# A change to a kernel

A Trainium2 kernel in raw Bass. Each change is traced through the code before it is run; then its result is given, and at the end why.

## The inputs

From the reference program:

~~~python
kernel_name = 'mk_xattn_ffn_d2_seqx_r8_266f6f'
~~~

The reference program's inputs, by name, type and shape:

~~~text
x: float32 [16, 56, 512]
ctx_4096: float32 [16, 1500, 512]
L0_xattn_conv_w: float32 [1, 2, 7]
L0_xattn_bn_gamma: float32 [1]
L0_xattn_bn_beta: float32 [1]
L0_ffn_router_w: float32 [512, 16]
L0_ffn_router_b: float32 [16]
L0_ffn_router_bias: float32 [16]
L0_ffn_ew1: float32 [16, 512, 128]
L0_ffn_eb1: float32 [16, 128]
L0_ffn_ew2: float32 [16, 512, 128]
L0_ffn_eb2: float32 [16, 128]
L0_ffn_ew3: float32 [16, 128, 512]
L0_ffn_eb3: float32 [16, 512]
L0_ffn_sw1: float32 [512, 256]
L0_ffn_sb1: float32 [256]
L0_ffn_sw2: float32 [512, 256]
L0_ffn_sb2: float32 [256]
L0_ffn_sw3: float32 [256, 512]
L0_ffn_sb3: float32 [512]
L1_xattn_Wq: float32 [512, 512]
L1_xattn_bq: float32 [512]
L1_xattn_Wk: float32 [512, 512]
L1_xattn_bk: float32 [512]
L1_ffn_W_base: float32 [512, 512]
L1_ffn_b_base: float32 [512]
L1_ffn_W_gate: float32 [8, 512]
L1_ffn_W_thr: float32 [512]
L1_ffn_b_thr: float32 [1]
L1_ffn_A_w: float32 [8, 16, 512]
L1_ffn_B_w: float32 [8, 512, 16]
~~~

## The kernel

This version passes the check below. Parts that the changes do not touch are left out, as marked.

~~~python
from contextlib import ExitStack
import concourse.bass as bass
from concourse import mybir
F32 = mybir.dt.float32
F32R = mybir.dt.float32r
I32 = mybir.dt.int32
BF16 = mybir.dt.bfloat16
ALU = mybir.AluOpType
ACT = mybir.ActivationFunctionType
AX = mybir.AxisListType
P = 128
BIG = 3.4028235e38
EPS = 1e-5
class Chain:
    def __init__(self, eng, sem, base=0):
        self.eng, self.sem, self.base, self.n = eng, sem, base, 0
    def step(self, ins):
        self.n += 1
        return ins.then_inc(self.sem, 1)
    def settle(self):
        self.eng.wait_ge(self.sem, self.base + self.n)
    def link(self, ins):
        self.step(ins)
        self.settle()
def bass_xattn_ffn_layers(nc, A, out):
    x_dram, ctx_dram = A["x"], A["ctx_4096"]
    B, C, D = x_dram.shape
    S = ctx_dram.shape[1]
    KD = D // P
    SP = 125
    SJ = S // SP
    SG = SJ // 4
    GW = 4 * SP
    R = 64
    T = B // 2
    TOK = B * R
    TOPK = 34
    NS = 40
    E, INTER = A["L0_ffn_ew1"].shape[0], A["L0_ffn_ew1"].shape[2]
    ES = E + 2
    GR = 4
    E1, RK = A["L1_ffn_A_w"].shape[0], A["L1_ffn_A_w"].shape[1]
    SCALE = float(D) ** -0.5
    ctx = ExitStack()
    with ctx:
        def sb(name, shape, dt=F32):
            return ctx.enter_context(nc.sbuf_tensor(name, shape, dt))
        def sem(name):
            return ctx.enter_context(nc.semaphore(name))
        PS = [ctx.enter_context(nc.psum_tensor(f"bank{i}", [P, 512], F32)) for i in range(3, 8)]
        PS3 = ctx.enter_context(nc.psum_tensor("banks012", [P, 3, 512], F32))
        bank = [PS3[:, 0, :], PS3[:, 1, :], PS3[:, 2, :]] + [t[:, :] for t in PS]
# ... lines 53 to 71 left out
        FT = work[:, 0:4 * 2 * GW].rearrange("p (s a n) -> p s a n", s=4, a=2)
# ... lines 73 to 134 left out
        STEPS = KD * SG
        with nc.sbuf_tensor("slots123", [P, 3 * SJ * D], F32) as slots123:
# ... lines 137 to 139 left out
        with ExitStack() as parts:
            def split_parts(name, width):
                return [parts.enter_context(nc.sbuf_tensor(f"{name}_{part}", [P, width], F32R)) for part in ("high", "low")]
# ... lines 143 to 151 left out
        h_parts = [a[:, :] for a in h2]
        names = """bf_ready searched rows_loaded sums_done partial_ready counts_done cmp_done dve_s pool_sel sel_ready flag_ready fb_tp_done fb_evac dve_fb dve_red pool_cr pool_over full_ready fsum_done fb_done wait_over act_over zeroed bias_loaded x_loaded const_loaded w_loaded ctx_loaded tp_done tp_evac ctxT_free
            ln_var ln_root ln_ready lnT_done lnT_evac pre_done pre_evac ph1 conv_in bn_a bn_b bn_c sig_in sig_out
            attT delta_ready delta_done delta_added router_done gates_ready gateT_done gateT_evac
            y0_done y_added wexp_loaded wexp_used h_done silu_done hT_ready y_done dve_ln dve_p1 dve_conv
# ... lines 157 to 164 left out
        def pairs_hw(t):
            return pair2[:, t * P:(t + 1) * P]
        block = ctx.enter_context(nc.Block())
        @block.sync
        def _(sp):
            sp.wait_ge(s["zeroed"], 1)
            for j in range(2):
                sp.dma_start(xnat[R * j:R * j + C, :, :],
# ... lines 173 to 177 left out
            def ctx_load(b, p):
                sp.dma_start(slot[p][0:SP], ctx_dram[b].rearrange("(j p) d -> p j d", p=SP)).then_inc(ctx_loaded[p], 16)
# ... lines 180 to 194 left out
            def load(dst, src):
                sp.dma_start(dst, src).then_inc(s["rows_loaded"], 16)
# ... lines 197 to 203 left out
            def expert_load(n, sl, e=None, h=None):
                if not (isinstance(n, int) and n < 2):
                    sp.wait_ge(s["w_split"], n - 1)
                if h is None:
                    w1, w2, w3d = A["L0_ffn_ew1"][e], A["L0_ffn_ew2"][e], A["L0_ffn_ew3"][e]
                else:
                    c = slice(h * INTER, (h + 1) * INTER)
                    w1, w2, w3d = A["L0_ffn_sw1"][:, c], A["L0_ffn_sw2"][:, c], A["L0_ffn_sw3"][c, :]
                sp.dma_start(w12[sl][:, 0], w1.rearrange("(k p) n -> p k n", p=P)).then_inc(wexp_loaded[sl], 16)
                sp.dma_start(w12[sl][:, 1], w2.rearrange("(k p) n -> p k n", p=P)).then_inc(wexp_loaded[sl], 16)
                sp.dma_start(w3[sl], w3d).then_inc(wexp_loaded[sl], 16)
            sp.wait_ge(s["pre_evac"], PRE_ACT)
            for m, v in enumerate((A["L0_ffn_sb3"], A["L1_ffn_b_base"])):
                sp.dma_start(bias_bc[:, m, :], v.rearrange("(a n) -> a n", a=1).broadcast_to([P, D])).then_inc(s["bias_loaded"], 16)
            for h in range(2):
                expert_load(h, h, h=h)
            with sp.Fori(0, E // 2) as i:
                for p in range(2):
                    expert_load(2 * i + p + 2, p, e=2 * i + p)
            sp.wait_ge(s["conv_in"], 1)
            def cslot_load(b, n, h):
                src = ctx_dram[b].rearrange("(j p) d -> p j d", p=SP)
                j = slice(h * SJ // 2, (h + 1) * SJ // 2)
                sp.dma_start(slot[n][0:SP, j], src[:, j]).then_inc(cslot_loaded[n], 16)
            for n in range(4):
                if n == 1:
                    sp.wait_ge(s["experts_done"], 1)
                for h in range(2):
                    cslot_load(n, n, h)
            with sp.Fori(0, T // 2 - 1) as i:
                for p in range(2):
                    for h in range(2):
                        sp.wait_ge(s[("o_half", "o_done")[h]], 2 * i + p + 1 + 2 * h)
                        for a in range(2):
                            cslot_load(4 * i + 2 * p + a + 4, 2 * p + a, h)
            for t in range(T):
                sp.wait_ge(s["fin_added"], t + 1)
                for j in range(2):
                    sp.dma_start(out[2 * t + j], xnat[R * j:R * j + C, t, :]).then_inc(s["stored"], 16)
            sp.wait_ge(s["stored"], 32 * T)
        @block.gpsimd
        def _(pool):
            pool.memset(xnat[:, :, :], 0.0).then_inc(s["zeroed"], 1)
            pool.memset(ones[:, :], 1.0).then_inc(s["zeroed"], 1)
            pool.memset(cpad[:, :, :], 0.0).then_inc(s["zeroed"], 1)
            pool.wait_ge(s["lnT_evac"], T)
            pool.memset(crucial, 0.0).then_inc(s["zeroed"], 1)
            pool.sem_inc(s["pool_sel"], 2)
            pool.wait_ge(s["zeroed"], 4)
            def split(b, p):
                pool.wait_ge(s["sel_ready"], b + 1)
                pool.sem_inc(s["pool_over"], 1)
                cols = bass.ds(b * R, C)
                pool.tensor_tensor(crucial[:, :, cols], sel[p][:, :, :], xnT[:, :, cols], ALU.mult).then_inc(s["pool_cr"], 1)
                pool.wait_ge(s["pool_cr"], b + 1)
                pool.sem_inc(s["pool_over"], 1)
                pool.tensor_tensor(xnT[:, :, cols], xnT[:, :, cols], crucial[:, :, cols], ALU.subtract).then_inc(s["pool_sel"], 1)
            with pool.Fori(0, T) as i:
                for p in range(2):
                    split(2 * i + p, p)
            def weights_low(n, p):
                pool.wait_ge(s["wh_done"], n + 1)
                pool.sem_inc(s["pool_over"], 1)
                pool.tensor_tensor(w2[p][1][:, :], wexp[p], w2[p][0][:, :].bitcast(F32), ALU.subtract).then_inc(s["w_split"], 1)
            weights_low(0, 0)
            weights_low(1, 1)
            pool.wait_ge(s["bias_loaded"], 32)
            for stage, which in ((2, 0), (4, 1)):
                pool.wait_ge(s["ln_ready"], stage * T)
                for t in range(T):
                    pool.tensor_tensor(xnat[:, t, :], xnat[:, t, :], bias_bc[:, which, :], ALU.add).then_inc(s["pool_bias"], 1)
                if which == 0:
                    with pool.Fori(0, E // 2) as i:
                        for p in range(2):
                            weights_low(2 * i + p + 2, p)
                    pool.wait_ge(s["q_evac"], 2 * KD)
                    pool.wait_ge(s["qbk_done"], 1)
                    with pool.Fori(0, T // 2) as i:
                        for p in range(2):
                            pool.wait_ge(s["o_done"], 2 * i + p + 1)
                            pool.tensor_copy(qring[:, p], qT[:, :, bass.ds((2 * i + p) * P, P)]).then_inc(s["q_ring"], 1)
        @block.scalar
        def _(act):
            def load(dst, src):
                act.dma_start(dst, src).then_inc(s["w_loaded"], 16)
            def row(a):
                return a.rearrange("(a n) -> a n", a=1)
            act.sem_inc(s["tp_evac"], 4)
            def ln_root(stage):
                act.wait_ge(s["ln_var"], stage + 1)
                act.activation(lns[:, :], lnv[:, :], ACT.Sqrt).then_inc(s["ln_root"], 1)
            def ln_evac(stage, parts=False):
                for t in range(T):
                    act.wait_ge(s["lnT_done"], stage * T + t + 1)
                    if parts:
                        act.activation(x_parts[0][:, :, t * P:(t + 1) * P],
                                       bank[4 + t % 4].rearrange("p (k n) -> p k n", k=KD), ACT.Copy).then_inc(s["xh_done"], 1)
                    act.activation(xnT[:, :, t * P:(t + 1) * P],
                                   bank[4 + t % 4].rearrange("p (k n) -> p k n", k=KD), ACT.Copy).then_inc(s["lnT_evac"], 1)
            def evac(b, p, g):
                act.wait_ge(s["tp_done"], b * KD * SG + g + 1)
                act.activation(ctxT[p][:, g // SG, (g % SG) * GW:(g % SG + 1) * GW],
                               bank[g % 4][:, 0:GW], ACT.Copy).then_inc(s["tp_evac"], 1)
            def search(b, p, last=False):
                for hp in range(8):
                    act.wait_ge(s["sums_done"], b * 8 + hp + 1)
                    act.activation(partial[hp % 2][0:SP, :], bank[4 + hp % 2][0:SP, 0:2 * P], ACT.Copy).then_inc(s["partial_ready"], 1)
                    if not last:
                        if hp == 0 and not (isinstance(b, int) and b == 0):
                            act.wait_ge(s["cmp_done"], b * 16)
                        for g in NEXT[hp]:
                            evac(b + 1, 1 - p, g)
            for g in range(KD * SG):
                evac(0, 0, g)
            ln_root(0)
            ln_evac(0)
            load(wq, A["L1_xattn_Wq"].rearrange("(k p) n -> p k n", p=P))
            load(wk, A["L1_xattn_Wk"].rearrange("(k p) n -> p k n", p=P))
            load(wb, A["L1_ffn_W_base"].rearrange("(k p) n -> p k n", p=P))
            load(aw, A["L1_ffn_A_w"].rearrange("e r d -> (e r) d"))
            for c in range(KD):
                load(bw[:, c, :].rearrange("p (e r) -> p e r", e=E1),
                     A["L1_ffn_B_w"][:, c * P:(c + 1) * P, :].rearrange("e p r -> p e r"))
            load(rw[:, :, :], A["L0_ffn_router_w"].rearrange("(k p) n -> p k n", p=P))
            load(eb3[:, :], A["L0_ffn_eb3"])
            load(rb_bc[:, 0, :], row(A["L0_ffn_router_b"]).broadcast_to([P, E]))
            load(rb_bc[:, 1, :], row(A["L0_ffn_router_bias"]).broadcast_to([P, E]))
            load(cw_bc[:, 0:14], A["L0_xattn_conv_w"].rearrange("a c k -> a (c k)").broadcast_to([P, 14]))
            load(cw_bc[:, 14:15], row(A["L0_xattn_bn_gamma"]).broadcast_to([P, 1]))
            load(cw_bc[:, 15:16], row(A["L0_xattn_bn_beta"]).broadcast_to([P, 1]))
            load(bthr_bc[:, :], row(A["L1_ffn_b_thr"]).broadcast_to([P, 1]))
            search(0, 0)
            with act.Fori(0, T - 1) as i:
                for p in range(2):
                    search(2 * i + 1 + p, 1 - p)
            search(B - 1, 1, last=True)
            act.wait_ge(s["flag_ready"], 1)
            with act.If(act.value_load(flag[0:1, 0:1], min_val=0, max_val=1) > 0):
                act.sem_inc(s["fb_evac"], 4)
                with act.Fori(0, T) as i:
                    for p in range(2):
                        act.wait_ge(s["ctxT_free"], 2 * i + p + 1)
                        for g in range(KD * SG):
                            act.wait_ge(s["fb_tp_done"], (2 * i + p) * KD * SG + g + 1)
                            act.activation(ctxT[p][:, g // SG, (g % SG) * GW:(g % SG + 1) * GW],
                                           bank[g % 4][:, 0:GW], ACT.Copy).then_inc(s["fb_evac"], 1)
            n = [0]
            def pre(dst, src):
                act.activation(dst, src, ACT.Copy).then_inc(s["pre_evac"], 1)
            def pre_wait():
                n[0] += 1
                act.wait_ge(s["pre_done"], n[0])
                return bank[4 + (n[0] - 1) % 4]
            b = pre_wait()
            pre(agT[:, :, 0:P], b.rearrange("p (k n) -> p k n", k=KD))
            b = pre_wait()
            pre(bT[:, :], b)
            act.wait_ge(s["searched"], 1)
            for k in range(KD):
                b = pre_wait()
                pre(wbT[:, k, :], b)
            b = pre_wait()
            pre(cols12[:, :], b[:, 0:12])
            pre(b12[:, 0, :], b[:, 16:16 + ES])
            pre(b12[:, 1, :], b[:, 48:48 + ES])
            pre(agT[:, :, P:P + E1], b[:, 80:80 + KD * E1].rearrange("p (k n) -> p k n", k=KD))
            pre(agT[:, :, P + E1], b[:, 0:4])
            for k in range(KD):
                b = pre_wait()
                pre(mq[:, k, :], b)
            act.wait_ge(s["bn_c"], 1)
            act.activation(sm[:, 4:5], sm[:, 3:4], ACT.Sqrt).then_inc(s["sig_out"], 1)
            act.wait_ge(s["sig_in"], 1)
            act.activation(zc[:, :], zc[:, :], ACT.Sigmoid).then_inc(s["sig_out"], 1)
            b = pre_wait()
            pre(uv[:, :, :], b[:, 0:8].rearrange("p (m k) -> p m k", m=2))
            pre(bqk[:, 5:6], b[:, 8:9])
            def weights_high(sl, turn):
                act.wait_ge(wexp_loaded[sl], turn * 48)
                act.activation(w2[sl][0][:, :], wexp[sl], ACT.Copy).then_inc(s["wh_done"], 1)
            weights_high(0, 1)
            weights_high(1, 1)
            ln_root(1)
            ln_evac(1, True)
            act.wait_ge(s["gates_ready"], 1)
            act.activation(lg2[:, :, :], lg[:, :, :], ACT.Exp).then_inc(s["logits_exp"], 1)
            def hidden(n, h, e):
                cols = slice(h * 512, (h + 1) * 512)
                act.wait_ge(s["h_done"], 2 * n + h + 1)
                act.sem_inc(s["act_over"], 1)
                act.activation(silu[h], bank[2 * h], ACT.Silu,
                               bias=b12[:, 0, e]).then_inc(s["silu_done"], 1)
                act.wait_ge(s["hT_ready"], 2 * n + h + 1)
                act.activation(h_parts[0][:, cols], hT[:, cols], ACT.Copy).then_inc(s["hh_done"], 1)
            def expert(n, e, e_next, sl, turn, more=True):
                hidden(n, 1, e)
                if more:
                    hidden(n + 1, 0, e_next)
                    act.wait_ge(s["y_done"], (n + 1) * T)
                    weights_high(sl, turn)
            def col(e):
                return bass.ds(e, 1)
            hidden(0, 0, slice(0, 1))
            expert(0, slice(0, 1), slice(1, 2), 0, 2)
            with act.Fori(0, E // 2 - 1) as i:
                for p in range(2):
                    n = 2 * i + p + 1
                    expert(n, col(n), col(n + 1), 1 - p, i + 2 + p)
            n = E - 1
            expert(n, slice(n, n + 1), slice(n + 1, n + 2), 1, E // 2 + 1)
            hidden(E, 1, slice(E, E + 1))
            hidden(E + 1, 0, slice(E + 1, E + 2))
            hidden(E + 1, 1, slice(E + 1, E + 2))
            ln_root(2)
            ln_evac(2)
            for y in range(2 * KD):
                act.wait_ge(s["q_done"], y + 1)
                act.activation(qT[:, y // 2, (y % 2) * 512:(y % 2 + 1) * 512], bank[4 + y % 4], ACT.Identity,
                               bias=uv[:, 1, y // 2:y // 2 + 1]).then_inc(s["q_evac"], 1)
            def f_evac(pair, e):
                act.wait_ge(s["ft_done"], pair * 2 * STEPS + 2 * e + 1)
                act.wait_ge(s["s_done"], pair * STEPS + e + 1)
                act.activation(FT[:, e % 4, 0, :], bank[3 + 2 * (e % 2)][:, 0:GW], ACT.Copy).then_inc(s["ft_act"], 1)
            def attention(pair, last=False):
                for e in range(4, STEPS):
                    f_evac(pair, e)
                if not last:
                    for e in range(2):
                        f_evac(pair + 1, e)
                act.wait_ge(s["neg_bias"], pair + 1)
                act.activation(probs.rearrange("p (g n) -> p g n", g=SG), PS3[:, :, 0:GW], ACT.Exp,
                               bias=am[:, 2:3], scale=SCALE, accum_out=am[:, 3:4]).then_inc(s["exp_done"], 1)
                if not last:
                    for e in range(2, 4):
                        f_evac(pair + 1, e)
                for g in range(SG):
                    act.wait_ge(s["pt_done"], pair * SG + g + 1)
                    act.activation(probsT[0:SP, 4 * g:4 * g + 4, :], bank[3 + g][0:SP, :].rearrange("p (j n) -> p j n", j=4),
                                   ACT.Copy).then_inc(s["pt_evac"], 1)
            for e in range(4):
                f_evac(0, e)
            with act.Fori(0, T - 1) as i:
                attention(i)
            attention(T - 1, last=True)
            ln_root(3)
            ln_evac(3)
            act.wait_ge(s["w_ready"], 1)
            act.activation(lg2[:, :, 0:9], lg[:, :, 0:9], ACT.Exp).then_inc(s["exp9"], 1)
            for t in range(2):
                act.wait_ge(s["hwT_done"], t + 1)
                act.activation(hT[:, t * 512:(t + 1) * 512], bank[2 + t], ACT.Copy).then_inc(s["hwT_evac"], 1)
        @block.tensor
        def _(pe):
            pe.sem_inc(s["o_done"], 2)
            pe.sem_inc(s["s_done"], 4)
            def mm(o, l, r, first, last):
                return pe.matmul(o, l, r, start=first, stop=last)
            def ln_turn(stage):
                for t in range(T):
                    pe.wait_ge(s["ln_ready"], stage * T + t + 1)
                    if t >= 4:
                        pe.wait_ge(s["lnT_evac"], stage * T + t - 3)
                    for k in range(KD):
                        ins = pe.transpose(bank[4 + t % 4][:, k * P:(k + 1) * P], normed[:, t, k * P:(k + 1) * P], ident[:, :])
                    ins.then_inc(s["lnT_done"], 1)
            pe.wait_ge(s["const_loaded"], 64)
            def turn_ctx(b, p, g):
                pe.wait_ge(s["tp_evac"], b * KD * SG + g + 1)
                for q in range(4):
                    ins = pe.transpose(bank[g % 4][:, q * SP:(q + 1) * SP],
                                       slot[p][0:SP, 4 * (g % SG) + q, (g // SG) * P:(g // SG + 1) * P], ident[0:SP, 0:SP])
                ins.then_inc(s["tp_done"], 1)
            def search(b, p, nxt=None, last=False):
                for hp in range(8):
                    h = hp % 2
                    ahead = [] if last else NEXT[hp]
                    for j in range(2):
                        if j == 1 and ahead:
                            if hp == 0:
                                pe.wait_ge(ctx_loaded[1 - p], nxt * 16)
                            turn_ctx(b + 1, 1 - p, ahead[0])
                        pe.wait_ge(s["cmp_done"], b * 16 + hp * 2 + j + 1)
                        for q in range(SJ):
                            ins = pe.matmul(bank[4 + h][0:SP, j * P:(j + 1) * P], above[2 * h + j][:, q * SP:(q + 1) * SP],
                                            identb[:, :], start=q == 0, stop=q == SJ - 1)
                    ins.then_inc(s["sums_done"], 1)
                    pe.wait_ge(s["partial_ready"], b * 8 + hp + 1)
                    for j in range(2):
                        ins = pe.matmul(bank[6 + h][:, j:j + 1], partial[h][0:SP, j * P:(j + 1) * P], onesb[0:SP, 0:1],
                                        start=True, stop=True)
                    ins.then_inc(s["counts_done"], 1)
                    for g in ahead[1:]:
                        turn_ctx(b + 1, 1 - p, g)
            pe.wait_ge(ctx_loaded[0], 16)
            for g in range(KD * SG):
                turn_ctx(0, 0, g)
            ln_turn(0)
            pe.wait_ge(s["bf_ready"], 2)
            search(0, 0, 1)
            with pe.Fori(0, T - 1) as i:
                for p in range(2):
                    search(2 * i + 1 + p, 1 - p, i + 2)
            search(B - 1, 1, last=True)
            pe.wait_ge(s["full_ready"], 1)
            mm(bank[4][0:1, 0:1], ones[:, 0:1], fsum[:, :], True, True).then_inc(s["fsum_done"], 1)
            pe.wait_ge(s["flag_ready"], 1)
            with pe.If(pe.value_load(flag[0:1, 0:1], min_val=0, max_val=1) > 0):
                with pe.Fori(0, T) as i:
                    for p in range(2):
                        pe.wait_ge(fb_loaded[p], (i + 1) * 16)
                        for g in range(KD * SG):
                            pe.wait_ge(s["fb_evac"], (2 * i + p) * KD * SG + g + 1)
                            for q in range(4):
                                ins = pe.transpose(bank[g % 4][:, q * SP:(q + 1) * SP],
                                                   slot[p][0:SP, 4 * (g % SG) + q, (g // SG) * P:(g // SG + 1) * P], ident[0:SP, 0:SP])
                            ins.then_inc(s["fb_tp_done"], 1)
            n = [0]
            freed = [0, 0, 0, 0]
            def job(evacs, build):
                if n[0] >= 4:
                    pe.wait_ge(s["pre_evac"], freed[n[0] % 4])
                build(bank[4 + n[0] % 4]).then_inc(s["pre_done"], 1)
                n[0] += 1
                job.total += evacs
                freed[(n[0] - 1) % 4] = job.total
            job.total = 0
            def j_rows(b):
                pe.transpose(b[:, 0:12], rows12, ident[0:12, 0:12])
                for m in range(2):
                    pe.transpose(b[:, 16 + 32 * m:16 + 32 * m + ES], b12rows[:, m, :], ident[0:ES, 0:ES])
                for k in range(KD):
                    ins = pe.transpose(b[:, 80 + k * E1:80 + (k + 1) * E1], gaterows[:, k * P:(k + 1) * P], ident[0:E1, 0:E1])
                return ins
            def j_aw(b):
                for k in range(KD):
                    ins = pe.transpose(b[:, k * P:(k + 1) * P], aw[:, k * P:(k + 1) * P], ident[:, :])
                return ins
            def j_bw(b):
                for c in range(KD):
                    ins = pe.transpose(b[:, c * P:(c + 1) * P], bw[:, c, :], ident[:, :])
                return ins
            def j_wb(k):
                def build(b):
                    for c in range(KD):
                        ins = pe.transpose(b[:, c * P:(c + 1) * P], wb[:, c, k * P:(k + 1) * P], ident[:, :])
                    return ins
                return build
            def j_mq(x):
                def build(b):
                    for k in range(KD):
                        ins = mm(b, wq[:, k, x * P:(x + 1) * P], wk[:, k, :], k == 0, k == KD - 1)
                    return ins
                return build
            def j_uv(b):
                for m, (w, at) in enumerate(((wq, 4), (wk, 8))):
                    for x in range(KD):
                        for k in range(KD):
                            mm(b[:, 4 * m + x:4 * m + x + 1], w[:, k, x * P:(x + 1) * P], cols12[:, at + k:at + k + 1],
                               k == 0, k == KD - 1)
                pe.wait_ge(s["pre_cc"], 1)
                return mm(b[:, 8:9], ones[:, :], bqk[:, 4:5], True, True)
            pe.wait_ge(s["w_loaded"], W_LOADS * 16)
            job(1, j_aw)
            job(1, j_bw)
            for k in range(KD):
                job(1, j_wb(k))
            pe.wait_ge(s["rows_loaded"], ROW_LOADS * 16)
            job(5, j_rows)
            for k in range(KD):
                job(1, j_mq(k))
            pe.wait_ge(s["pre_evac"], PRE_ACT - 2)
            pe.wait_ge(s["conv_in"], 1)
            for ch in range(2):
                ins = pe.transpose(bank[4][:, ch * P:(ch + 1) * P], st[:, ch].rearrange("p k a b -> p (k a b)"), ident[:, :])
            ins.then_inc(s["bn_a"], 1)
            pe.wait_ge(s["bn_b"], 1)
            mm(bank[5][:, 0:1], pathmean[:, :], sm[:, 0:1], True, True).then_inc(s["bn_a"], 1)
            pe.wait_ge(s["bn_b"], 2)
            mm(bank[5][:, 1:2], pathmean[:, :], sm[:, 2:3], True, True).then_inc(s["bn_a"], 1)
            pe.wait_ge(s["sig_out"], 2)
            pe.transpose(bank[6][:, 0:P], zc[:, :], ident[:, :]).then_inc(s["attT"], 1)
            job(2, j_uv)
            assert job.total == PRE_ACT
            pe.wait_ge(s["delta_ready"], 1)
            for t in range(T):
                if t >= 4:
                    pe.wait_ge(s["delta_added"], t - 3)
                for k in range(KD):
                    ins = pe.transpose(bank[t % 4][:, k * P:(k + 1) * P], xnT[:, k, t * P:(t + 1) * P], ident[:, :])
                ins.then_inc(s["delta_done"], 1)
            ln_turn(1)
            pe.wait_ge(s["lnT_evac"], 2 * T)
            for t in range(T):
                for k in range(KD):
                    ins = mm(bank[0][:, t * E:(t + 1) * E], xnT[:, k, t * P:(t + 1) * P], rw[:, k, :], k == 0, k == KD - 1)
            ins.then_inc(s["router_done"], 1)
            PASSES = ((0, 0), (0, 1), (1, 0))
            def hidden(n, h, sl):
                if h == 0:
                    pe.wait_ge(s["w_split"], n + 1)
                if not (isinstance(n, int) and n == 0):
                    pe.wait_ge(s["hT_ready"], 2 * n - 2 + h + 1)
                for m in range(2):
                    for k in range(KD):
                        for a, b in PASSES:
                            ins = mm(bank[2 * h + m], w12_parts[sl][a][:, m, k, :], x_parts[b][:, k, h * 512:(h + 1) * 512],
                                     k == 0 and a + b == 0, k == KD - 1 and a == 1)
                ins.then_inc(s["h_done"], 1)
            def outputs(n, h, sl):
                pe.wait_ge(s["h_split"], 2 * n + h + 1)
                for t in range(4 * h, 4 * h + 4):
                    if not (isinstance(n, int) and n == 0 and t < 4):
                        pe.wait_ge(s["y_added"], n * T + t - 3)
                    for a, b in PASSES:
                        ins = mm(bank[4 + t % 4], h_parts[a][:, t * P:(t + 1) * P], w3_parts[sl][b], a + b == 0, a == 1)
                    ins.then_inc(s["y_done"], 1)
            def expert(n, sl):
                hidden(n, 1, sl)
                outputs(n, 0, sl)
                hidden(n + 1, 0, 1 - sl)
                outputs(n, 1, sl)
# ... lines 625 to 645 left out
            ln_turn(2)
            pe.wait_ge(s["lnT_evac"], 3 * T)
            for y in range(2 * KD):
                if y >= 4:
# ... lines 650 to 659 left out
            pe.wait_ge(s["q_evac"], 2 * KD)
            def turn(pair, p, e):
                g, k = e // KD, e % KD
                for a in range(2):
                    pe.wait_ge(s[("ft_act", "ft_dve")[a]], pair * STEPS + e + 1)
                    for q in range(4):
                        ins = pe.transpose(bank[3 + 2 * (e % 2) + a][:, q * SP:(q + 1) * SP],
                                           slot[2 * p + a][0:SP, 4 * g + q, k * P:(k + 1) * P], ident[0:SP, 0:SP])
                    ins.then_inc(s["ft_done"], 1)
            def score(pair, p, e):
                g, k = e // KD, e % KD
                pe.wait_ge(s["ft_act"], pair * STEPS + e + 3)
                pe.wait_ge(s["ft_dve"], pair * STEPS + e + 3)
                for a in range(2):
                    rows = slice(R * a, R * a + R)
                    ins = mm(bank[g][rows, 0:GW], qring[:, p, k, rows], FT[:, e % 4, a, :], k == 0, k == KD - 1)
                ins.then_inc(s["s_done"], 1)
            def attention(pair, p, loads):
                pe.wait_ge(s["q_ring"], pair + 1)
                for e in range(STEPS):
                    score(pair, p, e)
                    if e + 4 < STEPS:
                        turn(pair, p, e + 4)
                if loads is not None:
                    for a in range(2):
                        pe.wait_ge(cslot_loaded[2 * (1 - p) + a], loads * 32)
                    for e in range(4):
                        turn(pair + 1, 1 - p, e)
                    pe.wait_ge(s["ft_act"], (pair + 1) * STEPS + 6)
                    pe.wait_ge(s["ft_dve"], (pair + 1) * STEPS + 6)
                pe.wait_ge(s["exp_done"], pair + 1)
                for g in range(SG):
                    for q in range(4):
                        ins = pe.transpose(bank[3 + g][0:SP, q * P:(q + 1) * P], probs[:, (4 * g + q) * SP:(4 * g + q + 1) * SP], ident[:, :])
                    ins.then_inc(s["pt_done"], 1)
                pe.wait_ge(s["o_added"], pair + 1)
                for j in range(SJ):
                    if j % 4 == 0:
                        pe.wait_ge(s["pt_evac"], pair * SG + j // 4 + 1)
                    for a in range(2):
                        rows = slice(R * a, R * a + R)
                        ins = mm(bank[7][rows, :], probsT[0:SP, j, rows], slot[2 * p + a][0:SP, j, :], j == 0, j == SJ - 1)
                    if j == SJ // 2 - 1:
                        ins.then_inc(s["o_half"], 1)
                ins.then_inc(s["o_done"], 1)
            pe.sem_inc(s["ft_act"], 2)
            pe.sem_inc(s["ft_dve"], 2)
            pe.sem_inc(s["o_added"], 1)
            for a in range(2):
                pe.wait_ge(cslot_loaded[a], 32)
            for e in range(4):
                turn(0, 0, e)
            with pe.Fori(0, T // 2 - 1) as i:
                for p in range(2):
                    attention(2 * i + p, p, i + 1 + p)
            attention(T - 2, 0, T // 2)
            attention(T - 1, 1, None)
            ln_turn(3)
            pe.wait_ge(s["lnT_evac"], 4 * T)
            for t in range(T):
                for k in range(KD):
                    ins = mm(bank[0][:, t * 9:(t + 1) * 9], xnT[:, k, t * P:(t + 1) * P], agT[:, k, P:P + 9], k == 0, k == KD - 1)
            ins.then_inc(s["gl_done"], 1)
            for t in range(T):
                for k in range(KD):
                    ins = mm(bank[2 + t // 4][:, (t % 4) * P:(t % 4 + 1) * P], xnT[:, k, t * P:(t + 1) * P], agT[:, k, 0:P], k == 0, k == KD - 1)
                if t % 4 == 3:
                    ins.then_inc(s["h9_done"], 1)
            def base(t):
                if t >= 4:
                    pe.wait_ge(s["fin_added"], t - 3)
                for k in range(KD):
                    mm(bank[4 + t % 4], xnT[:, k, t * P:(t + 1) * P], wbT[:, k, :], k == 0, False)
            def low_rank(t):
                mm(bank[4 + t % 4], hT[:, t * P:(t + 1) * P], bT[:, :], False, True).then_inc(s["fin_done"], 1)
            for t in range(4):
                base(t)
            for t in range(T):
                if t % 4 == 0:
                    pe.wait_ge(s["hw_ready"], t // 4 + 1)
                ins = pe.transpose(bank[2 + t // 4][:, (t % 4) * P:(t % 4 + 1) * P], pairs_hw(t), ident[:, :])
                if t % 4 == 3:
                    ins.then_inc(s["hwT_done"], 1)
            pe.wait_ge(s["hwT_evac"], 1)
            for t in range(4):
                low_rank(t)
            pe.wait_ge(s["hwT_evac"], 2)
            for t in range(4, T):
                base(t)
                low_rank(t)
        @block.vector
        def _(dve):
            ln = Chain(dve, s["dve_ln"])
            def layernorm(stage):
                for t in range(T):
                    ln.step(dve.bn_stats(bnst[:, t, :], xnat[:, t, :]))
                ln.settle()
                for t in range(T):
                    ln.step(dve.bn_aggr(bnmv[:, t, :], bnst[:, t, :]))
                ln.settle()
                dve.tensor_scalar(lnv[:, :], bnmv[:, :, 1], EPS, None, ALU.add).then_inc(s["ln_var"], 1)
                dve.wait_ge(s["ln_root"], stage + 1)
                ln.link(dve.reciprocal(lnr[:, :], lns[:, :]))
                for t in range(T):
                    dve.tensor_scalar(normed[:, t, :], xnat[:, t, :], bnmv[:, t, 0:1], lnr[:, t:t + 1],
                                      ALU.subtract, ALU.mult).then_inc(s["ln_ready"], 1)
            dve.sem_inc(s["ctxT_free"], 2)
            dve.wait_ge(s["zeroed"], 2)
            dve.wait_ge(s["x_loaded"], 32)
            layernorm(0)
            dve.wait_ge(s["lnT_evac"], T)
            dve.wait_ge(s["zeroed"], 4)
            dve.wait_ge(s["const_loaded"], 64)
            ini = Chain(dve, s["pre_dve"])
            dve.tensor_copy(identb[:, :], ident[:, :]).then_inc(s["bf_ready"], 1)
            dve.memset(onesb[:, :], 1.0).then_inc(s["bf_ready"], 1)
            ini.link(dve.memset(full[:, :], 0.0))
            def bc(ap, n):
                return ap.unsqueeze(2).broadcast_to([P, KD, n])
            def over_wait():
                dve.sem_inc(s["wait_over"], 1)
            def sort_1(ch, b, p):
                if ch.n:
                    ch.settle()
                dve.wait_ge(s["tp_evac"], (b + 1) * KD * SG + 4)
                ch.step(dve.tensor_copy(cands[p], ctxT[p][:, :, 0:C]))
                ch.step(dve.memset(thr_ns[p][:, 0, :], BIG))
                ch.step(dve.memset(thr_ns[p][:, 1, :], float(TOPK)))
            def sort_2(ch, p):
                ch.settle()
                over_wait()
                for k in range(KD):
                    ch.step(dve.max(sorted15[p][:, k, 0:8], cands[p][:, k, :]))
            def sort_3(ch, p):
                ch.settle()
                over_wait()
                for k in range(KD):
                    ch.step(dve.match_replace(out=spare56[:, k, :], in_to_replace=sorted15[p][:, k, 0:8], in_values=cands[p][:, k, :],
                                              imm_value=-BIG))
            def sort_4(ch, p):
                ch.settle()
                over_wait()
                for k in range(KD):
                    ch.step(dve.max(sorted15[p][:, k, 8:16], spare56[:, k, :]))
                ch.settle()
            def compare(p, n, h):
                w = 7 >> n
                for k in (2 * h, 2 * h + 1):
                    dve.tensor_scalar(above[k], ctxT[p][:, k, :], sorted15[p][:, k, w:w + 1], None, ALU.is_gt).then_inc(s["cmp_done"], 1)
            def picks(ch, b, p):
                thr = bc(thr_ns[p][:, 0, :], C)
                flat = lambda t: t[:, :, :].rearrange("p k c -> p (k c)")
                def one():
                    ch.step(dve.tensor_tensor(fnew, sorted15[p][:, :, 14], thr_ns[p][:, 0, :], ALU.is_ge))
                    ch.step(dve.tensor_scalar(s1[:, :], thr_ns[p][:, 1, :], -1.0, float(TOPK), ALU.mult, ALU.add))
                    ch.step(dve.tensor_tensor(f1[:, :, :], cands[p], thr, ALU.is_equal))
                def two():
                    ch.settle()
                    ch.step(dve.tensor_tensor(full[:, :], full[:, :], fnew, ALU.add))
                    ch.step(dve.tensor_tensor_scan(flat(f2), reset[:, :], flat(f1), 0.0, ALU.mult, ALU.add))
                def three():
                    ch.settle()
                    ch.step(dve.tensor_tensor(f2[:, :, :], f2[:, :, :], f1[:, :, :], ALU.mult))
                def four():
                    ch.settle()
                    ch.step(dve.tensor_tensor(f1[:, :, :], cands[p], thr, ALU.is_ge))
                    ch.step(dve.tensor_tensor(f2[:, :, :], f2[:, :, :], bc(s1[:, :], C), ALU.is_le))
                def five():
                    ch.settle()
                    dve.wait_ge(s["pool_sel"], b + 1)
                    dve.tensor_tensor(sel[p][:, :, :], f1[:, :, :], f2[:, :, :], ALU.mult).then_inc(s["sel_ready"], 1)
                return [one, two, three, four, five]
            def search(b, p, first=False, last=False):
                ch = Chain(dve, s["dve_s"], SORT_STEPS if first else SORT_STEPS - PICK_STEPS + b * SEARCH_STEPS)
                pieces = [] if first else picks(ch, b - 1, 1 - p)
                def step(n, h):
                    w = 7 >> n
                    ks = slice(2 * h, 2 * h + 2)
                    counts = bank[6 + h][:, 0:2]
                    dve.wait_ge(s["counts_done"], b * 8 + 2 * n + h + 1)
                    ch.link(dve.tensor_scalar(okay[:, ks], counts, TOPK - 0.5, None, ALU.is_lt))
                    over_wait()
                    ch.step(dve.copy_predicated(thr_ns[p][:, 0, ks], okay[:, ks], sorted15[p][:, ks, w]))
                    ch.step(dve.copy_predicated(thr_ns[p][:, 1, ks], okay[:, ks], counts))
                    if n < 3:
                        ch.step(dve.copy_predicated(sorted15[p][:, ks, 0:w], okay[:, ks].unsqueeze(2).broadcast_to([P, 2, w]),
                                                    sorted15[p][:, ks, w + 1:2 * w + 1]))
                    ch.settle()
                for n in range(3):
                    for h in range(2):
                        step(n, h)
                        compare(p, n + 1, h)
                        if pieces:
                            pieces.pop(0)()
                        if not last:
                            if (n, h) == (1, 1):
                                sort_1(ch, b + 1, 1 - p)
                            if (n, h) == (2, 0):
                                sort_2(ch, 1 - p)
                            if (n, h) == (2, 1):
                                sort_3(ch, 1 - p)
                step(3, 0)
                if not last:
                    sort_4(ch, 1 - p)
                    compare(1 - p, 0, 0)
                step(3, 1)
                if not last:
                    compare(1 - p, 0, 1)
                assert ch.n == SEARCH_STEPS - (SORT_STEPS if last else 0) - (PICK_STEPS if first else 0), ch.n
            ch0 = Chain(dve, s["dve_s"])
            sort_1(ch0, 0, 0)
            for sort in (sort_2, sort_3, sort_4):
                sort(ch0, 0)
            for h in range(2):
                compare(0, 0, h)
            search(0, 0, first=True)
            with dve.Fori(0, T - 1) as i:
                for p in range(2):
                    search(2 * i + 1 + p, 1 - p)
            search(B - 1, 1, last=True)
            end = Chain(dve, s["dve_s"], SORT_STEPS - PICK_STEPS + B * SEARCH_STEPS - SORT_STEPS)
            for piece in picks(end, B - 1, 1):
# ... lines 882 to 975 left out
            def gates_of(k, path):
                return attA[:, (2 * k + path) * B:(2 * k + path + 1) * B].unsqueeze(2).broadcast_to([P, B, R])
# ... lines 978 to 992 left out
            for t in range(T):
                cols = slice(t * P, (t + 1) * P)
                dve.wait_ge(s["lnT_evac"], T + t + 1)
                dve.tensor_tensor(x_parts[1][:, :, cols], xnT[:, :, cols], x_parts[0][:, :, cols].bitcast(F32),
                                  ALU.subtract).then_inc(s["x_split"], 1)
# ... lines 998 to 1000 left out
            def over(ap, n):
                return ap.unsqueeze(2).broadcast_to([P, ap.shape[1], n])
            def per_tile(ap):
                return ap.unsqueeze(1).broadcast_to([P, T, ap.shape[1]])
# ... lines 1005 to 1014 left out
            def ranks(v, n, low, res):
                q, q2 = (pair_tables[:, a, 0:T * n * n].rearrange("p (t a b) -> p t a b", t=T, a=n) for a in range(2))
                mine = v.unsqueeze(3).broadcast_to([P, T, n, n])
                other = v.unsqueeze(2).broadcast_to([P, T, n, n])
                rt.step(dve.tensor_tensor(q, other, mine, ALU.is_gt))
                rt.link(dve.tensor_tensor(q2, other, mine, ALU.is_equal))
                rt.link(dve.tensor_tensor(q2, q2, low.unsqueeze(1).broadcast_to([P, T, n, n]), ALU.mult))
                rt.link(dve.tensor_tensor(q, q, q2, ALU.add))
                rt.link(dve.tensor_reduce(res, q, AX.X, ALU.add))
# ... lines 1024 to 1046 left out
            def hidden(n, h, e):
                cols = slice(h * 512, (h + 1) * 512)
                dve.wait_ge(s["silu_done"], 2 * n + h + 1)
                dve.scalar_tensor_tensor(out=hT[:, cols], in0=bank[2 * h + 1], scalar=b12[:, 1, e],
                                         in1=silu[h], op0=ALU.add, op1=ALU.mult).then_inc(s["hT_ready"], 1)
                dve.wait_ge(s["hh_done"], 2 * n + h + 1)
                dve.tensor_tensor(h_parts[1][:, cols], hT[:, cols], h_parts[0][:, cols].bitcast(F32), ALU.subtract).then_inc(s["h_split"], 1)
            def outputs(n, h, e):
                for t in range(4 * h, 4 * h + 4):
                    dve.wait_ge(s["y_done"], n * T + t + 1)
                    if t == 0 and not (isinstance(n, int) and n == 0):
                        dve.wait_ge(s["y_added"], n * T)
                    dve.scalar_tensor_tensor(out=xnat[:, t, :], in0=bank[4 + t % 4], scalar=gate[:, t, e],
                                             in1=xnat[:, t, :], op0=ALU.mult, op1=ALU.add).then_inc(s["y_added"], 1)
            def expert(n, e, e_next):
                hidden(n, 1, e)
                outputs(n, 0, e)
                hidden(n + 1, 0, e_next)
                outputs(n, 1, e)
            def col(e):
                return bass.ds(e, 1)
# ... lines 1068 to 1089 left out
            def f_evac(pair, e):
                dve.wait_ge(s["ft_done"], pair * 2 * STEPS + 2 * e + 2)
                dve.wait_ge(s["s_done"], pair * STEPS + e + 1)
                dve.tensor_copy(FT[:, e % 4, 1, :], bank[4 + 2 * (e % 2)][:, 0:GW]).then_inc(s["ft_dve"], 1)
            def attention(pair, last=False):
                at = Chain(dve, s["dve_at"], pair * 6)
                def group_max(g):
                    dve.wait_ge(s["s_done"], pair * STEPS + KD * (g + 1) + 4)
                    at.step(dve.tensor_reduce(gmax[:, g:g + 1], bank[g][:, 0:GW], AX.X, ALU.max))
# ... lines 1099 to 1158 left out
PRE_ACT = 5 + 1 + 1 + 4 + 4 + 2
SORT_STEPS = 3 + 12
PICK_STEPS = 3 + 2 + 1 + 2
SEARCH_STEPS = SORT_STEPS + PICK_STEPS + 2 * (4 * 3 + 3)
FALLBACK_STEPS = 1 + 20 + 16 + 3 + PICK_STEPS + 1 + 2
NEXT = [[0, 1, 2], [3, 4, 5], [6, 7, 8], [9, 10, 11], [], [], [], []]
W_LOADS = 4 + 4 + 1 + 1 + 2 + 3 + 1
ROW_LOADS = 3 + 1 + 4
_INS = ['x', 'ctx_4096', 'L0_xattn_conv_w', 'L0_xattn_bn_gamma', 'L0_xattn_bn_beta', 'L0_ffn_router_w', 'L0_ffn_router_b',
# ... lines 1168 to 1171 left out
def _constants():
# ... lines 1173 to 1180 left out
    return {"ident": np.eye(128, dtype=np.float32),
            "pathmean": (path[:, None] == path[None, :]).astype(np.float32) / 64,
            "lower": np.tile(np.concatenate(low), (128, 1)),
            "reset": np.tile(reset.reshape(-1), (128, 1))}
def kernel(**inputs):
# ... lines 1186 to 1193 left out
    for name, v in given.items():
        a = _np.ascontiguousarray(v)
        arrays[f"in_{name}_dram"] = a
        A[name] = nc.dram_tensor(f"in_{name}_dram", a.shape, _mybir.dt.from_np(a.dtype), kind="ExternalInput").ap()
    out = nc.dram_tensor("out_0_dram", (16, 56, 512), _mybir.dt.float32, kind="ExternalOutput").ap()
# ... lines 1199 to 1202 left out
~~~

## The check

Each version is built for the chip and then run in the instruction-level simulator with its race detector on. The run must end, and the outputs must be finite and agree with the reference within bounds. A version can fail by a data race, a semaphore race, a deadlock, NaN or inf, wrong values, a read of memory that it has not written, or a refusal by the build. The simulator fills memory that was never written with NaN and refuses most reads of bytes that still belong to an earlier tile. The race detector takes semaphore waits and drains, with what follows from them, as order. Queue order serves between TensorE's matmuls and transposes, except in the row-tile case below; on another engine it does not order a compute instruction's write after an earlier compute instruction's read, whatever the distance. It also counts as data races, when nothing orders them, two engines on one PSUM bank and 32-partition quadrant, reads included; two matmuls from different row tiles of one tiling mode into one bank and quadrant; and two Pool instructions in which different Q7 cores both read or both write the same 16 partitions, the cores being counted from each operand's start partition. A wait on an engine's compute instruction covers its earlier compute instructions. Most reads of SBUF or PSUM bytes last written under another tensor's name are refused, padding included.

## Change 1, to the kernel above

~~~diff
--- before.py
+++ after.py
@@ -313,9 +313,9 @@
                             act.wait_ge(s["cmp_done"], b * 16)
                         for g in NEXT[hp]:
                             evac(b + 1, 1 - p, g)
+            ln_root(0)
             for g in range(KD * SG):
                 evac(0, 0, g)
-            ln_root(0)
             ln_evac(0)
             load(wq, A["L1_xattn_Wq"].rearrange("(k p) n -> p k n", p=P))
             load(wk, A["L1_xattn_Wk"].rearrange("(k p) n -> p k n", p=P))
@@ -498,6 +498,7 @@
             for g in range(KD * SG):
                 turn_ctx(0, 0, g)
             ln_turn(0)
+            pe.wait_ge(s["lnT_evac"], T)
             pe.wait_ge(s["bf_ready"], 2)
             search(0, 0, 1)
             with pe.Fori(0, T - 1) as i:
@@ -767,8 +768,6 @@
             dve.wait_ge(s["zeroed"], 2)
             dve.wait_ge(s["x_loaded"], 32)
             layernorm(0)
-            dve.wait_ge(s["lnT_evac"], T)
-            dve.wait_ge(s["zeroed"], 4)
             dve.wait_ge(s["const_loaded"], 64)
             ini = Chain(dve, s["pre_dve"])
             dve.tensor_copy(identb[:, :], ident[:, :]).then_inc(s["bf_ready"], 1)
~~~

### Trace

1. The hunks, in order.
   - Scalar queue: `ln_root(0)` moves ahead of the twelve `evac(0, 0, g)`. It touches `ln_var`, `ln_root`, `lnv`, `lns`, `tp_evac`, banks 0-3 and `ctxT[0]`.
   - Tensor queue: `pe.wait_ge(s["lnT_evac"], T)` is added between `ln_turn(0)` and `search(0, 0, 1)`. T is 8.
   - Vector queue: the waits `lnT_evac >= T` and `zeroed >= 4` after `layernorm(0)` are removed.

2. Can the moved root close a cycle? ScalarE now waits for `ln_var >= 1`. VectorE increments it after `zeroed >= 2`, `x_loaded >= 32` and its own bn steps. Pool's first three memsets wait for nothing, and the x loads precede `ctx_load` on sync. Nothing printed on that path needs `tp_evac` or a ScalarE result. PE meanwhile runs groups 0..3 on the initial `tp_evac` of 4 and stops at g=4, which needs 5. After the root, `evac(0,0,0)` gives 5, and g=11 ends at 16. VectorE waits for `ln_root >= 1`, which comes earlier than before. No cycle.

3. Does PE still reach `lnT_evac` 8? `ln_turn(0)` needs `ln_ready` 1..8, and from t=4 `lnT_evac` 1..4. ScalarE enters `ln_evac(0)` after the twelve evacs and counts to 8 without needing search. The added wait is met. Stage 1 increments come far later, so 8 has one meaning.

4. What did the removed `lnT_evac` wait protect in PSUM? `ln_turn(0)` fills banks 4-7; ScalarE reads the last at t=4..7. Search writes `bank[4 + h]` and `bank[6 + h]` from PE after `cmp_done`. Formerly `cmp_done >= 1` implied `lnT_evac >= 8`. Now VectorE can compare while ScalarE still reads bank 7, but PE holds its first search matmul until 8. VectorE reads banks 6/7 only after `counts_done >= 1`, which PE gives after that wait. The PSUM side is ordered.

5. Does early sorting read `ctxT[0]` unready? `sort_1` waits for `(b + 1) * KD * SG + 4` = 12 + 4 = 16, meaning all twelve evacs. `cands` is copied after that, and `compare(0, 0, h)` reads the same `ctxT[0]`. For the next context `evac(1, 1, g)` goes to `ctxT[1]` and needs PE turns issued inside search, after the new wait. Sorting for b=1 waits for 28. Ordered.

6. Which waits went with `zeroed >= 4`? Increment 3 is the `cpad` memset, increment 4 the `crucial` memset. Pool itself waits for 4 before `split(0,0)`. VectorE's `five` needs `pool_sel >= b + 1`: 1 and 2 come from the initial `sem_inc`, b=2 needs 3, which is the first split's subtract. That completion follows both memsets, so it covers them. At b=15 it needs 16. The convolution's use of `cpad` comes after searching, so its zeros are ordered by `pool_sel`.

7. Does `split` see finished `xnT`? Pool waits for `lnT_evac >= 8` before the fourth memset, and `sel_ready` still orders `sel[p]`. Early `sel` would only wait longer in Pool. Nothing missing.

8. Does `normed` lose its protection at stage 1? PE's stage 0 transposes precede its search matmuls, so `counts_done` seen by VectorE covers them. VectorE also inherits `lnT_evac` 8 through PE's wait, covering stage 0 reads by ScalarE. `lnv` is read by the root that VectorE waited for.

9. Could an early VectorE write hit bytes that PE still reads in `normed`? Between `layernorm(0)` and the first `counts_done`, VectorE writes `identb`, `onesb`, `full`, `cands[0]`, `thr_ns[0]`, `sorted15[0]`, `spare56` and `above[0..3]`. `crucial` has its memset held behind `lnT_evac >= T`, which hints that it shares bytes with `normed`. `cands[p]` and `above[k]` are also views. Their backing tensors are in left-out lines, so an overlap can be neither shown nor excluded. `ctxT[0]` was already filled beside the layer norm. The risk remains open, without a printed fault.

10. `identb` and `onesb` are still guarded by `bf_ready >= 2` and `const_loaded >= 64`. Step counts on `dve_s` and `dve_ln` are unchanged, since only waits were removed.

11. Weighing: the riskiest new overlap is VectorE's `cands` and `above` writes beside PE's reads of `normed` and ScalarE's reads of banks 4-7. The banks are closed by `pe.wait_ge(s["lnT_evac"], T)`; the SBUF half depends on unseen placement. A pass is forecast, with a data race on shared SBUF bytes as the chief alternative.

Verdict before the run: it passes the check (chance of passing: 69 in 100).

### Result

The version passed the check.

## Why change 1 passed

A near version failed with a data race:

~~~text
PsumBankConflict: PSUM bank conflict (core 0): PE WRITE(bank4) and the earlier Activation READ(bank4) both use PSUM bank 1, partitions 0-31, and nothing orders them: the earlier instruction is Activation instruction #18 and engine PE is only synchronized with Activation instructions through #17.
Prior Instruction I-459 : ACT Activation wait:S[lnT_done]>=5 out=[dt.float32@xnT_set+512:[[4096, 128], [1024, 4], [1, 128]]] in=[dt.float32@bank4_set:[[512, 128], [1, 512]], 0, 1, 0] func=ActivationFunctionType.Copy  update:S[lnT_evac]++1
[cut]
~~~

From that version to this one:

~~~diff
--- before.py
+++ after.py
@@ -499,4 +499,5 @@
                 turn_ctx(0, 0, g)
             ln_turn(0)
+            pe.wait_ge(s["lnT_evac"], T)
             pe.wait_ge(s["bf_ready"], 2)
             search(0, 0, 1)
~~~

The weak place is the reuse of banks 4 to 7 once VectorE no longer waits for `lnT_evac`. `ln_turn(0)` makes PE wait for `lnT_evac` only up to `t - 3`, which is 4 at t=7. The ScalarE copies for t=4..7 are therefore not covered when search starts.

The near version's message shows this. Activation instruction #18 is one root, twelve `evac` copies and the fifth `ln_evac` copy, t=4, with `lnT_done` at 5. PE is known to be ordered only through #17, the t=3 copy. PE's write to bank4 is most likely the first search matmul, `bank[4 + h]` with h=0; the message gives no PE id. In the passing version `pe.wait_ge(s["lnT_evac"], T)` covers all eight copies first. Before the change, VectorE's own wait for `lnT_evac` stood before its `bf_ready` increments and its compares, so PE's waits on `bf_ready` and then `cmp_done` carried that order.

The deciding rule is in the message, and the Trainium skill's page "PSUM — Partial Sum Buffer" agrees: two engines must not use one bank and quadrant at once. `zeroed >= 4` could go because Pool waits for it itself, and `five` waits for `pool_sel`, which from b=2 on needs a finished split. The near fault on a chip was not run; that page describes a collision error and wrong data when the accesses overlap.

The trace in hindsight. The forecast was right. Step 4 decided it: it found that the removed VectorE wait had reached PE through `cmp_done`, and that PE's new wait replaces it for banks 4 to 7. Step 9 rested on left-out placement of `cands`, `above`, `normed` and `crucial`; the pass settles for the simulator that those early writes raise no race. Step 6 rested on left-out lines for the use of `cpad`, and the pass likewise shows no race there. Whether `normed` and `crucial` share bytes remains unprinted.

To carry over. When a wait is removed from one engine, check which other engine inherited order from it through a later semaphore, especially where a rotating bank loop's own waits stop short of its last four reads.
